# A change to a kernel

A Trainium2 kernel in raw Bass. Each change is traced through the code before it is run; then its result is given, and at the end why.

## The inputs

From the reference program:

~~~python
kernel_name = 'mk_adj_preln_d1_adj_256_38f256'
_drawn_inputs = setup_inputs
def setup_inputs(seed: int = 0):
    np.random.seed(seed)
    _w = jnp.asarray
    def _rec_inputs():
        import jax
        import jax.numpy as jnp
        _gk = jax.random.key(seed)
        x = -0.0005207 + 1.001 * jax.random.normal(jax.random.fold_in(_gk, 1), (8192, 256), jnp.float32)
        _w = (1.0 + jnp.arange(8192, dtype=jnp.float32)) ** -0.5
        _w = _w / _w.mean()
        _pij = jnp.clip(0.000488281 * _w[:, None] * _w[None, :], 0.0, 1.0)
        _a = jax.random.uniform(jax.random.fold_in(_gk, 2), (8192, 8192)) < _pij
        _a = jnp.logical_or(_a, jnp.eye(8192, dtype=bool))
        _af = _a.astype(jnp.float32)
        adj = _af
        return x, adj
    x, adj = _rec_inputs()
    def _L0_gnn_setup():
        import jax, jax.numpy as jnp
        import numpy as np
        N = 8192
        F = 256
        NEG_INF = -9000000000000000.0
        ALPHA = 0.2
        THRESH = 1e-06
        key = jax.random.key(seed)
        k1, k2, k3, k4 = jax.random.split(key, 4)
        x = jax.random.normal(k1, (N, F), jnp.float32)
        h0 = jax.random.normal(k2, (N, F), jnp.float32)
        limit = float(np.sqrt(6.0 / (2 * F + 1)) * 1.414)
        a = jax.random.uniform(k3, (2 * F, 1), jnp.float32, -limit, limit)
        temp = jnp.zeros((5,), jnp.float32)
        adj = jax.random.bernoulli(k4, 0.005, (N, N)).astype(jnp.float32)
        adj = jnp.maximum(adj, jnp.eye(N, dtype=jnp.float32))
        return {'x': x, 'h0': h0, 'a': a, 'temp': temp, 'adj': adj, 'l': 1}
    _L0_gnn_all = _L0_gnn_setup()
    _L0_gnn_in = {k: v for k, v in _L0_gnn_all.items() if k in ('h0', 'a', 'temp', )}
    del _L0_gnn_all
    return {
        "x": x,
        "adj": adj,
        "L0_gnn_h0": _L0_gnn_in["h0"],
        "L0_gnn_a": _L0_gnn_in["a"],
        "L0_gnn_temp": _L0_gnn_in["temp"],
    }
def setup_inputs(seed=0):
    import zlib
    import numpy as np
    out = dict(_drawn_inputs(seed))
    spreads = {'L0_gnn_temp': (0.0, 0.8)}
    factors = {}
    for name, (base, spread) in spreads.items():
        noise = np.random.default_rng([zlib.crc32(name.encode()), seed]).standard_normal(out[name].shape)
        drawn = base * np.exp(spread * noise) if base else spread * noise
        out[name] = jnp.asarray(drawn.astype(out[name].dtype))
    for name, factor in factors.items():
        out[name] = (out[name] * factor).astype(out[name].dtype)
    return out
~~~

## The kernel

This version passes the check below. Parts that the changes do not touch are left out, as marked.

~~~python
import concourse.bass as bass
from concourse import mybir
from contextlib import ExitStack
fp32 = mybir.dt.float32
i32 = mybir.dt.int32
bf16 = mybir.dt.bfloat16
ALU = mybir.AluOpType
ACT = mybir.ActivationFunctionType
AX = mybir.AxisListType
def adj_preln_kernel(nc, x, adj, h0, a, temp, out):
    N, F = x.shape
    P = 128
    NT = N // P
    AUG = F + 8
    COL_F2, COL_F1 = F, F + 1
    GT = 8
    HALF = N // 2
    NG = NT // GT
# ... lines 19 to 21 left out
    CP = N // CW // 2
# ... lines 23 to 30 left out
    NB = N // FW
    EMPTY = float(-2 ** (NB + 8))
    J0 = float(127 * FW - 1)
    OUT = float(2 * N)
# ... lines 35 to 41 left out
    with ctx:
# ... lines 43 to 46 left out
        def sem(name):
            return ctx.enter_context(nc.semaphore(name))
        haug_d = nc.dram_tensor("haug_d", (N, AUG), fp32).ap()
        feat_d = nc.dram_tensor("feat_d", (N, F), fp32).ap()
        f2_d = nc.dram_tensor("f2_d", (NT, P), fp32).ap()
        f3_d = nc.dram_tensor("f3_d", (3, NT, P), bf16).ap()
        dense_d = nc.dram_tensor("dense_d", (N, F), fp32).ap()
        pt_d = nc.dram_tensor("pt_d", (NT, P, N), fp32).ap()
        sc_d = nc.dram_tensor("sc_d", (P, N), fp32).ap()
        ident = sb("ident", [P, P])
        zeros = sb("zeros", [P, P])
        a_row = sb("a_row", [P, 2 * F])
        temp_b = sb("temp_b", [P, 5])
        coe = sb("coe", [P, 5])
        one_m = sb("one_m", [P, 5])
        one_c0 = sb("one_c0", [P, 2])
# ... lines 63 to 73 left out
        SELF = sb("SELF", [P, NT])
# ... lines 75 to 89 left out
        R = sb("R", [P, 6 * CW + 2 * CB * AUG + AUG])
        W2 = sb("W2", [P, 2, N])
# ... lines 92 to 111 left out
        SG = sb("SG", [P, 2, N], bf16)
# ... lines 113 to 158 left out
        IDR = sb("IDR", [P, RING, KR], i32)
        WSR = sb("WSR", [P, RING, KR])
        M24 = sb("M24", [P, K])
        U = sb("U", [P, KR])
        JNKW = sb("JNKW", [P, K])
        JNKV = sb("JNKV", [P, K])
        JNKD = sb("JNKD", [P, KC])
        JNKP = sb("JNKP", [P, KC])
        ZB = sb("ZB", [P, P], bf16)
        IDS = sb("IDS", [P, 2, KR], i32)
        HTS = sb("HTS", [P, 2, AUG])
        FTS = sb("FTS", [P, 2, F])
        SC0 += [FTS[:].rearrange("p u f -> p (u f)")]
        XHO = sb("XHO", [P, 3, 2, F])
        XTS, H0S, OTS = (XHO[:, i] for i in range(3))
        KB = XHO[:, 0:2].rearrange("p a b f -> p a (b f)")
        COLS = XHO[:, 2].rearrange("p a f -> p (a f)")[:, 0:FW // 2].bitcast(bf16)
        HT0 = XHO[:, 2, 1]
        VAL = sb("VAL", [P, K])
        TOP = sb("TOP", [P, K])
        SCR = sb("SCR", [P, 2, K + 1])
        WS = sb("WS", [P, 2, K + 1])
        WQ = sb("WQ", [P, K + 1])
        cnt = sb("cnt", [P, 16])
        msm = sb("msm", [P, 2, 10])
        ksm = sb("ksm", [1, 8])
        back = sb("back", [1, NT])
        ONE_R = sb("ONE_R", [1, NT])
        lkey = sb("lkey", [1, 3, NT])
        st = sb("st", [P, GT, 6])
        mv = sb("mv", [P, 5, GT])
        sm = sb("sm", [P, 2, 6, GT])
        jnk = DG[:, 0].rearrange("p k e -> p (k e)").rearrange("p (b f) -> p b f", f=F)
        f2t = sb("f2t", [NT, P])
        f3t = sb("f3t", [NT, 3, P], bf16)
        f2r = sb("f2r", [NT, P])
        dsm = sb("dsm", [P, 16])
        Zc = sb("Zc", [P, 2 * CP])
        Mc = sb("Mc", [P, 2 * CP])
        Qc = sb("Qc", [P, 2 * CP])
        T0 = sb("T0", [P, F])
        XT, H0T, OT, FT, T2 = XTS[:, 0], H0S[:, 0], OTS[:, 0], FTS[:, 0], FTS[:, 1]
        TP = [pb(f"TP{u}", [P, CW]) for u in range(2)]
        ACCS = [pb(f"ACC{u}", [P, 2 * F])[:, 0:F] for u in range(2)]
        ACC = ACCS[0]
        MISC = pb("MISC", [P, 4 * P])
        OWNB = pb("OWNB", [P, 4 * P])
        ACC0 = OWNB[:, 0:F]
        SPW, MOV, SUMS, SPR = MISC[:, 0:K], MISC[:, 32:32 + K], MISC[:, 64:64 + 2 * KC], MISC[:, 112:112 + K + 2]
        BUILD = [TP[u][:, FW:2 * FW] for u in range(2)]
        TURN = TP[1][:, FW:FW + P]
        KP = [TP[u][:, 0:FW] for u in range(2)]
        class Steps:
            def __init__(self, eng, s, base, per):
                self.eng, self.s, self.base, self.per, self.k = eng, s, base, per, 0
            def mark(self, ins):
                self.k += 1
                ins.then_inc(self.s, 1)
            def need(self):
                self.eng.wait_ge(self.s, self.base + self.k)
            def __call__(self, ins):
                self.mark(ins)
# ... lines 221 to 227 stand in the diff
        x_free = [sem(f"x_free{u}") for u in range(2)]
        var_ready = sem("var_ready")
        sqrt_made = sem("sqrt_made")
        norm_ready = sem("norm_ready")
# ... lines 232 to 238 stand in the diff
        f2_turned = sem("f2_turned")
        f2_copied = sem("f2_copied")
        f2_stored = sem("f2_stored")
        adj_loaded = [[sem(f"adj_loaded{u}{h}") for h in range(2)] for u in range(2)]
        diag_loaded = sem("diag_loaded")
        tri_set = sem("tri_set")
        fold_set = sem("fold_set")
        drop_set = sem("drop_set")
        f2b_loaded = sem("f2b_loaded")
        sg_ready = [[sem(f"sg_ready{u}{h}") for h in range(2)] for u in range(2)]
        folded = sem("folded")
        self_ready = sem("self_ready")
        keys_taken = [sem(f"keys_taken{u}") for u in range(2)]
        mask_loaded = [sem(f"mask_loaded{h}") for h in range(2)]
        mask_ready = sem("mask_ready")
        def half(h):
            return slice(h * HALF, (h + 1) * HALF)
        def at_least(eng, s, v):
            if not (isinstance(v, int) and v <= 0):
                eng.wait_ge(s, v)
        def load_adj(sp, t, u, h):
            sp.dma_start(W2[:, u, half(h)], adj[(t + 1) * P:(t + 2) * P, half(h)]).then_inc(adj_loaded[u][h], 16)
        def signs(act, t, q, u, h):
            act.wait_ge(adj_loaded[u][h], 16 * q + 16)
            nc.scalar.activation(SG[:, u, half(h)], W2[:, u, half(h)], ACT.Sign, scale=2.0 ** 100,
                                 bias=ABOVE[:], accum_out=DEG[:, u, h:h + 1]).then_inc(sg_ready[u][h], 1)
            if h == 0:
                nc.scalar.mul(SDG[:, u], ident[:], DROP[:, bass.ds(t + 1, 1)]).then_inc(self_ready, 1)
        def fold(pe, t, q, u, b0, b1):
            if b0 == 0:
                at_least(pe, keys_taken[u], q)
                nc.tensor.matmul(KP[u], FOLD[:, 0], COLS[:], start=True, stop=False)
            for b in range(b0, b1):
                if b % (NB // 2) == 0:
                    pe.wait_ge(sg_ready[u][b // (NB // 2)], q + 1)
                nc.tensor.matmul(KP[u], FOLD[:, b], SG[:, u, b * FW:(b + 1) * FW], start=False, stop=False)
            if b1 == NB:
                off = pe.value_load(OFFS[0:1, bass.ds(t + 1, 1)], min_val=0, max_val=FW - P)
                pe.wait_ge(self_ready, t + 1)
                nc.tensor.matmul(KP[u], SDG[:, u], PLACE[:, bass.ds(off, FW)], start=False, stop=True).then_inc(folded, 1)
# ... lines 279 to 290 stand in the diff
                    sp.dma_start(W2[:, 1, half(0)], adj[0:P, half(0)]).then_inc(mask_loaded[0], 16)
            sp.dma_start(W2[:, 1, half(1)], adj[0:P, half(1)]).then_inc(mask_loaded[1], 16)
            for h in range(2):
                sp.wait_ge(mask_ready, h + 1)
                load_adj(sp, 1, 1, h)
        def prepare_gpsimd(pool):
            nc.gpsimd.memset(zeros[:], 0.0)
            nc.gpsimd.memset(H[:, :, :, F + 2:AUG], 0.0).then_inc(pads_set, 1)
            nc.gpsimd.memset(R[:, HO + 2 * GT * AUG:], 0.0)
            nc.gpsimd.memset(ONES_K[:], 1.0)
            nc.gpsimd.memset(SLOTW[:], 1.0)
            nc.gpsimd.memset(ABOVE[:], -2.0 ** -27)
            nc.gpsimd.iota(KB[:, 0], pattern=[[1, FW]], base=-FW // 2, channel_multiplier=0, allow_small_or_imprecise_dtypes=True)
            nc.gpsimd.memset(ONE_R[:], 1.0)
            nc.gpsimd.memset(ONESB[:], 1.0)
            nc.gpsimd.memset(ZB[:], 0.0)
            nc.gpsimd.memset(TRI[:], 1.0)
            nc.gpsimd.iota(IOTAE[:], pattern=[[1, P]], base=0, channel_multiplier=0, allow_small_or_imprecise_dtypes=True)
            nc.gpsimd.iota(IOTA1[:], pattern=[[1, P]], base=1, channel_multiplier=0, allow_small_or_imprecise_dtypes=True)
            nc.gpsimd.memset(kcc[:], 0.0)
            nc.gpsimd.memset(DOWN[:], -BIG)
            nc.gpsimd.memset(FLG[:, 0:1], 0.0)
            nc.gpsimd.memset(CTL[:, 0], 1)
            nc.gpsimd.memset(JT[:, 0:1], 0)
            nc.gpsimd.memset(ROWE[:, 0:1], 0.0)
            nc.gpsimd.memset(WE[:, 0:1], 0.0)
            nc.gpsimd.iota(NEGD[:], pattern=[[-1, KC]], base=1, channel_multiplier=0, allow_small_or_imprecise_dtypes=True)
            nc.gpsimd.iota(PIDX[:], pattern=[[0, 1]], base=0, channel_multiplier=1, allow_small_or_imprecise_dtypes=True)
            nc.gpsimd.iota(ED[:, K:K + 1], pattern=[[0, 1]], base=1, channel_multiplier=1, allow_small_or_imprecise_dtypes=True)
            nc.gpsimd.memset(PLACE[:], 0.0)
            for b in range(NB):
                nc.gpsimd.memset(DROP[:, b * FW // P:(b + 1) * FW // P], -2.0 ** (b + 1))
            nc.gpsimd.iota(OFFS[:].rearrange("one (g s) -> one g s", s=FW // P), pattern=[[0, NT * P // FW], [-P, FW // P]], base=FW - P, channel_multiplier=0).then_inc(tri_set, 1)
            pool.wait_ge(tri_set, 1)
            nc.gpsimd.memset(NEGD[:, 0:1], 2.0 ** 20)
            nc.gpsimd.memset(SLOTW[:, 0:1], 0.0)
            nc.gpsimd.memset(SLOTW[:, KC - 1:KC], float(2 - KC))
            nc.gpsimd.affine_select(out=TRI[:], in_=TRI[:], compare_op=ALU.is_gt, fill=0.0, base=0,
                                    pattern=[[1, P]], channel_multiplier=-1)
            nc.gpsimd.iota(back[:], pattern=[[-1, NT]], base=NT, channel_multiplier=0, allow_small_or_imprecise_dtypes=True)
            nc.gpsimd.memset(ident[:], 0.0).then_inc(ident_made, 1)
# ... lines 332 to 357 stand in the diff
                ins.then_inc(h_made, 1)
                act.drain().then_inc(x_free[u], 1)
                if g == 4:
                    act.wait_ge(tri_set, 1)
                    act.wait_ge(drop_set, 1)
                if g in (4, 5):
                    signs(act, 0, 0, 0, g - 4)
# ... lines 365 to 377 stand in the diff
                for b in range(GT):
                    ins = nc.vector.bn_stats(st[:, b, :], X[:, u, b])
                step(ins)
                nc.vector.tensor_tensor(mv[:, 0], st[:, :, 1], st[:, :, 4], ALU.add)
                nc.vector.tensor_tensor(mv[:, 1], st[:, :, 1], st[:, :, 4], ALU.subtract)
                step(nc.vector.tensor_tensor(mv[:, 2], st[:, :, 2], st[:, :, 5], ALU.add))
                nc.vector.tensor_tensor(mv[:, 3], mv[:, 1], mv[:, 1], ALU.mult)
                step(nc.vector.tensor_scalar(mv[:, 4], mv[:, 2], 1.0 / F, EPS, ALU.mult, ALU.add))
                nc.vector.scalar_tensor_tensor(sm[:, u, 0], mv[:, 3], 0.25, mv[:, 4], ALU.mult,
                                               ALU.add).then_inc(var_ready, 1)
            def norm(g):
                u = g % 2
                dve.wait_ge(sqrt_made, g + 1)
                step(nc.vector.reciprocal(sm[:, u, 2], sm[:, u, 1]))
                step(nc.vector.tensor_tensor(sm[:, u, 3], sm[:, u, 2], sm[:, u, 0], ALU.mult))
                step(nc.vector.tensor_tensor(sm[:, u, 2], sm[:, u, 3], sm[:, u, 1], ALU.add))
                step(nc.vector.reciprocal(sm[:, u, 3], sm[:, u, 2]))
                step(nc.vector.tensor_scalar_mul(sm[:, u, 4], sm[:, u, 3], 2.0))
                nc.vector.scalar_tensor_tensor(sm[:, u, 5], mv[:, 0], -0.5, sm[:, u, 4], ALU.mult,
                                               ALU.mult).then_inc(norm_ready, 1)
            def dots(g, b0, b1):
                u = g % 2
                if b0 == 0:
                    dve.wait_ge(h_made, g + 1)
                else:
                    step.need()
                for b in range(b0, b1):
                    for k, (col, w) in enumerate(((COL_F1, a_row[:, 0:F]), (COL_F2, a_row[:, F:2 * F]))):
                        ins = nc.vector.scalar_tensor_tensor(jnk[:, 2 * (b - b0) + k], H[:, u, b, 0:F], 1.0, w, ALU.mult, ALU.mult,
                                                             accum_out=H[:, u, b, col:col + 1])
                if b1 < GT:
                    step.mark(ins)
                else:
                    step(ins)
                    nc.vector.tensor_copy(F1[:, g * GT:(g + 1) * GT], H[:, u, :, COL_F1])
                    nc.vector.tensor_copy(F2[:, g * GT:(g + 1) * GT], H[:, u, :, COL_F2]).then_inc(h_done[u], 1)
            dve.wait_ge(pads_set, 1)
            stats(0)
            dve.wait_ge(ident_made, 2)
            for b in range(NB):
                nc.vector.tensor_scalar_mul(FOLD[:, b], ident[:], float(2 ** (b + 8)))
            nc.vector.tensor_scalar_mul(COLS[:], KB[:, 0], 2.0 ** -8)
# ... lines 420 to 431 stand in the diff
                dots(g, 0, GT // 2)
# ... lines 433 to 439 stand in the diff
                    own(nc.vector.tensor_scalar(SELF2[:], SELF[:], 2 * NEG, -NEG, ALU.mult, ALU.add))
                    nc.vector.tensor_tensor(DROP[:], DROP[:], SELF[:], ALU.mult).then_inc(drop_set, 1)
                    own.end()
            step.end()
            dve.wait_ge(h_done[1], NG // 2)
            step = Steps(dve, self_step, 2, 4)
            step(nc.vector.tensor_tensor(SSELF[:], F1[:], F2[:], ALU.add))
            step(nc.vector.scalar_tensor_tensor(SSELF[:], SSELF[:], ALPHA, SSELF[:], ALU.mult, ALU.max))
            step(nc.vector.tensor_tensor(SSELF[:], SSELF[:], SELF2[:], ALU.min))
            nc.vector.tensor_scalar(HOLD[:], SELF[:], -1.0, 1.0, ALU.mult, ALU.add)
            step(nc.vector.tensor_scalar(SELF2[:], SELF[:], 2.0, float(-N), ALU.mult, ALU.add))
            step.end()
        def feat_steps(step, acc, hrow, invz, rows, coef, t, ft):
            step(nc.vector.tensor_tensor(coef, one_m[:, 2:3], rows, ALU.subtract))
            step(nc.vector.tensor_scalar(t, hrow, coef, None, ALU.mult))
            step(nc.vector.scalar_tensor_tensor(t, acc, invz, t, ALU.mult, ALU.add))
            step(nc.vector.tensor_scalar(ft, t, -THRESH, THRESH, ALU.max, ALU.min))
            return nc.vector.tensor_tensor(ft, t, ft, ALU.subtract)
        f2r_loaded = sem("f2r_loaded")
        f3_made = sem("f3_made")
        built = sem("built")
        sc_made = sem("sc_made")
        sc_leaky = sem("sc_leaky")
        sc_kept = [sem(f"sc_kept{i}") for i in range(NSC)]
        top0_ready = sem("top0_ready")
        ht0_loaded = sem("ht0_loaded")
        scb_loaded = [sem(f"scb_loaded{w}") for w in range(2)]
        sq0_made = sem("sq0_made")
        turned0 = sem("turned0")
        ptb_ready = sem("ptb_ready")
        ptb_kept = [sem(f"ptb_kept{w}") for w in range(2)]
        acc0_ready = sem("acc0_ready")
        feat0_made = sem("feat0_made")
        feat0_kept = sem("feat0_kept")
        NCH = N // FW
        deg_taken = sem("deg_taken")
        lists_kept = sem("lists_kept")
        own_h_loaded = [sem(f"own_h_loaded{u}") for u in range(2)]
        counts_ready = sem("counts_ready")
        sums_made = sem("sums_made")
        ctl_ready = sem("ctl_ready")
        edges_ready = sem("edges_ready")
        spread = sem("spread")
        tail_ready = sem("tail_ready")
        tail_begun = sem("tail_begun")
        gathered = [sem(f"gathered{u}") for u in range(2)]
        parts_ready = sem("parts_ready")
        moved = sem("moved")
        top_ready = sem("top_ready")
        w_made = sem("w_made")
        sums_ready = sem("sums_ready")
        w_spread = sem("w_spread")
        we_made = sem("we_made")
        rw_ready = sem("rw_ready")
        diag_begun = sem("diag_begun")
        diag_ready = sem("diag_ready")
        prod_ready = sem("prod_ready")
        feat_made = sem("feat_made")
        feat_kept = [sem(f"feat_kept{u}") for u in range(2)]
        s1_step = sem("s1_step")
        s2_step = sem("s2_step")
        s3_step = sem("s3_step")
        def turns(eng, body, head, stop, last, between=None):
# ... lines 503 to 517 left out
        def gather_slots(pool, t, g, ids, table, w, arrived, **limit):
            slots = slots_of(pool, t)
            def one(k):
# ... lines 521 to 524 left out
            def some(k):
                for i in range(k, k + KG):
                    one(i)
# ... lines 528 to 551 left out
        def diagonals(act, t, u, weights, begun, done):
            slots = slots_of(act, t)
            def one(k):
                nc.scalar.mul(DG[:, u, k], ident[:], weights[:, k:k + 1])
            first_slots(act, slots, one)
            act.drain().then_inc(begun, 1)
            other_slots(act, slots, one)
# ... lines 559 to 565 left out
        with nc.Block() as block:
            @block.sync
            def _(sp):
                prepare_sync(sp)
                def body(t, q, u, live):
                    if isinstance(t, int) and t == NS - 2:
# ... lines 572 to 574 left out
                        sp.dma_start(F2B, f2_d.rearrange("t p -> (t p)").rearrange("(one n) -> one n", one=1).broadcast_to([P, N])).then_inc(f2b_loaded, 16)
                    if live(2):
# ... lines 577 to 579 left out
                        else:
                            at_least(sp, feat_made, ts - 1)
                        sp.dma_start(HTS[:, us], haug_d[bass.ds(ts * P + P, P), :]).then_inc(own_h_loaded[us], 16)
                    if 0 <= t < NT if isinstance(t, int) else True:
                        at_least(sp, turned0, t - 1)
# ... lines 585 to 592 left out
                    if live(-4):
                        for h in range(2):
                            sp.wait_ge(sg_ready[u][h], q + 2)
                            sp.dma_start(W2[:, u, half(h)], adj[bass.ds(t * P + 5 * P, P), half(h)]).then_inc(adj_loaded[u][h], 16)
                sp.wait_ge(f2_copied, 1)
                sp.dma_start(f2_d, f2t[:]).then_inc(f2_stored, 16)
                for w in range(2):
                    sp.sem_inc(ptb_kept[w], 16)
# ... lines 601 to 612 left out
                for u in range(2):
                    sp.wait_ge(h_stored[u], 16 * (NG // 2))
# ... lines 615 to 634 left out
            def _(act):
                prepare_scalar(act)
                def weights(t, q, u):
                    act.wait_ge(top_ready, t + 1)
                    nc.scalar.activation(WS[:, u], SCR[:, u], ACT.Exp, bias=msm[:, u, 1:2],
# ... lines 640 to 649 left out
                def scores(c0, c1):
                    for c in range(c0, c1):
                        act.wait_ge(built, c + 1)
                        at_least(act, sc_kept[c % NSC], 16 * (c // NSC))
                        nc.scalar.activation(SC0[c % NSC], BUILD[c % 2], ACT.Identity, bias=F1[:, 0:1]).then_inc(sc_made, 1)
                def weigh0(j, n, w):
                    act.wait_ge(scb_loaded[w], 16 * n + 16)
                    nc.scalar.activation(SCB[:, w], SCB[:, w], ACT.Exp, bias=M0[:, 17:18], accum_out=ZB0[:, bass.ds(j, 1)]).then_inc(sq0_made, 1)
# ... lines 658 to 699 left out
            def _(pool):
                prepare_gpsimd(pool)
                def body(t, q, u, live):
                    pool.wait_ge(ctl_ready, t + 1)
                    pool.wait_ge(prod_ready, t + 1)
                    gather_slots(pool, t + 1, G[:, u], IDS[:, u], haug_d, AUG, gathered[u], bounds_check=N - 1, oob_is_err=False)
                    pool.wait_ge(tail_ready, t + 1)
                    pool.sem_inc(tail_begun, 1)
                    gather_tail(pool, G[:, u], IDT[:, u:u + 1], haug_d, AUG, gathered[u], bounds_check=N - 1, oob_is_err=False)
                turns(pool, body, 0, NS - 1, NS)
            @block.tensor
            def _(pe):
                prepare_tensor(pe)
                def build(c0, c1):
                    for c in range(c0, c1):
                        pe.wait_ge(f2r_loaded, 32)
                        at_least(pe, sc_made, c - 1)
# ... lines 717 to 764 left out
                pe.sem_inc(prod_ready, 2)
                for u in range(2):
                    pe.wait_ge(h_done[u], NG // 2)
# ... lines 768 to 786 left out
            def _(dve):
# ... lines 788 to 791 left out
                def body(t, q, u, live):
# ... lines 793 to 797 left out
                    A_ = Steps(dve, s1_step, t * 33 if kk > 16 else t * 29 + 4 * HEAD, per)
                    B_, C_ = (Steps(dve, s_, t_ * n_, n_) for s_, t_, n_ in ((s2_step, tb, 4), (s3_step, tc, 7)))
# ... lines 800 to 802 left out
                    deg, want, n, neq, n_all, D, pre, left, end = (cnt[:, i:i + 1] for i in range(9))
# ... lines 804 to 852 left out
                    if on_c:
                        dve.wait_ge(sums_ready, tc + 1)
                        C_.mark(nc.vector.reciprocal(invz, s[:, 2:3]))
# ... lines 856 to 868 left out
                    if on_c:
                        C_.need()
                        C_.mark(stt(coef, q_z, -0.5, one_m[:, 2:3], ALU.mult, ALU.add))
# ... lines 872 to 881 left out
                    if on:
                        A_.need()
                        tt(TWO[:, 0:kk], E9[:, kk:2 * kk], E9[:, 0:kk], ALU.is_lt)
                        A_.mark(tt(JK[:, 0, 0:2 * kk].rearrange("p (e k) -> p e k", e=2), E9[:, 0:2 * kk].rearrange("p (e k) -> p e k", e=2),
                                   CI[:, 0:kk].rearrange("p (e k) -> p e k", e=1).broadcast_to([P, 2, kk]), ALU.add))
# ... lines 887 to 900 left out
                        dve.wait_ge(prod_ready, tc + 3)
                        C_.mark(stt(T0[:], ACCS[uc], invz, T0[:], ALU.mult, ALU.add))
                    if on_b:
                        dve.wait_ge(w_spread, tb + 1)
                        stt(JNKW[:], IOTAK, kb, SPW, ALU.is_equal, ALU.mult, accum_out=WE[:, cb]).then_inc(we_made, 1)
                    if on:
                        A_.mark(swap(JK[:, 1, 0:2 * kk], TOPR[:, 0:8], JK[:, 0, 0:2 * kk], 0.0))
                        A_.need()
                    if on_c:
                        C_.need()
                        at_least(dve, feat_kept[uc], 16 * qc)
                        C_.mark(ts(FTS[:, uc], T0[:], -THRESH, THRESH, ALU.max, ALU.min))
                    if on:
                        A_.mark(mx(TOPR[:, 8:16], JK[:, 1, 0:2 * kk]))
                        A_.need()
                    if on_c:
                        C_.need()
                        tt(FTS[:, uc], T0[:], FTS[:, uc], ALU.subtract).then_inc(feat_made, 1)
                    if on:
                        if kk > 16:
                            A_.mark(swap(JK[:, 0], TOPR[:, 8:16], JK[:, 1], 0.0))
                            A_.need()
                        if kk > 16:
                            A_(mx(TOPR[:, 16:24], JK[:, 0]))
                        A_(ts(TOP[:], TOPR[:], J0, 0.0, ALU.subtract, ALU.max))
                        A_(stt(VAL[:], TOP[:], 0.0, ONES_K[:], ALU.is_gt, ALU.mult, accum_out=n))
                        A_(stt(neq, n, 2.0, want, ALU.mult, ALU.not_equal))
                        A_.mark(stt(n_all, neq, DENSE, n, ALU.mult, ALU.add))
                        A_.mark(stt(ED[:, 0:K], TOP[:], 1.0 + OUT, VAL[:], ALU.subtract, ALU.mult))
                        A_.need()
                        ts(RC[:], NEGD[:], n_all, 0.0, ALU.add, ALU.max).then_inc(counts_ready, 1)
                        ts(PENM[:, u], VAL[:], 2 * NEG, -NEG, ALU.mult, ALU.add)
                        if on_b:
                            dve.wait_ge(lists_kept, tb + 1)
                        ts(IDS[:, u], ED[:, 0:KR], OUT, None, ALU.add)
                        dve.wait_ge(sums_made, t + 1)
                        A_(stt(JNKD[:], SUMS[:, 0:KC], float(P), SLOTW[:], ALU.is_gt, ALU.mult, accum_out=D))
                        A_.mark(ts(CTL[0:1, col, 0], D[0:1], 1.0, None, ALU.add))
                        A_.mark(stt(JNKP[:, 0:KC - 1], IOTAE[:, 0:KC - 1], D, SUMS[:, KC + 1:2 * KC], ALU.is_equal, ALU.mult, accum_out=pre))
                        ts(FLG[0:1, col], SUMS[0:1, KC - 1:KC], float(P), None, ALU.is_gt)
                        A_.mark(ts(left, n_all, D, 0.0, ALU.subtract, ALU.max))
                        A_.need()
                        dve.sem_inc(ctl_ready, 1)
                        A_.mark(ts(AGE[:], IOTAE[:], pre, None, ALU.is_ge))
                        A_.mark(tt(end, pre, left, ALU.add))
                        A_.mark(tt(ED[:, K + 1:K + 2], pre, D, ALU.subtract))
                        A_.need()
                        stt(RE[:, u], IOTAE[:], end, AGE[:], ALU.is_lt, ALU.mult).then_inc(edges_ready, 1)
                        A_.mark(stt(kcc[:, u:u + 1], D[0:1], 1.0, kcc[:, u:u + 1], ALU.add, ALU.add))
                        ts(MASKD[:, u], IOTAE[:, 0:KR], D, None, ALU.is_lt)
                        A_.need()
                        ts(CTL[0:1, col, 1], kcc[:, u:u + 1], 16.0, None, ALU.mult)
                        dve.wait_ge(spread, t + 1)
                        A_.mark(ts(ke, SPR[:, K + 1:K + 2], -1.0, PIDX[:], ALU.mult, ALU.add))
                        A_.mark(ts(ROWE[:, col], SPR[:, K:K + 1], 0.0, None, ALU.add))
                        A_.need()
                        A_(stt(JNKV[:], IOTAK, ke, SPR[:, 0:K], ALU.is_equal, ALU.mult, accum_out=VE[:]))
                        ts(IDT[:, u:u + 1], VE[:], OUT, None, ALU.add).then_inc(tail_ready, 1)
                        if on_b:
                            dve.wait_ge(rw_ready, tb + 1)
                        ts(RT[:, u], IOTA1[:], ROWE[:, col], None, ALU.is_equal)
                        A_.end()
                    if on_b:
# ... lines 964 to 970 stand in the diff
                    dve.wait_ge(f3_made, 1)
                    tt(f2r[:], f2t[:], f3t[:, 0], ALU.subtract).then_inc(f3_made, 1)
                    dve.wait_ge(f3_made, 2)
                    nc.vector.tensor_copy(f3t[:, 1], f2r[:]).then_inc(f3_made, 1)
# ... lines 975 to 980 stand in the diff
                        stt(SC0[c % NSC], SC0[c % NSC], ALPHA, SC0[c % NSC], ALU.mult, ALU.max).then_inc(sc_leaky, 1)
                        dve.wait_ge(sc_leaky, 2 * c + 1)
                        nc.vector.reduce_max(M0[:, c:c + 1], SC0[c % NSC], AX.X).then_inc(sc_leaky, 1)
                    if c1 == NCH:
                        dve.wait_ge(sc_leaky, 2 * NCH)
                        top0(nc.vector.reduce_max(M0[:, 16:17], M0[:, 0:NCH], AX.X))
                        top0.mark(nc.vector.tensor_scalar_mul(M0[:, 17:18], M0[:, 16:17], -1.0))
                        top0.need()
                        dve.sem_inc(top0_ready, 1)
                for t in range(HEAD):
                    body(t, t // 2, t % 2, lambda l: 0 <= t - l < NS)
                    if t < 2:
                        leak0(t * NCH // 2, (t + 1) * NCH // 2)
                nc.vector.memset(TOPR[:, KL:K], 0.0)
                with dve.Fori(HEAD // 2, NS // 2) as q:
                    for u in range(2):
                        body(2 * q + u, q, u, lambda l: True)
                for t in range(NS - 1, NS + 3):
                    body(t, t // 2, t % 2, lambda l: 0 <= t - l < NS)
                step = Steps(dve, s3_step, NS * 7, 11 + 2 * (NT // 8) + NT // RING)
                dve.wait_ge(lists_kept, NS)
                dve.wait_ge(sq0_made, 2 * NT)
                step.mark(nc.vector.reduce_sum(ZQ[:, 0, 0:1], ZB0[:], AX.X))
                step(nc.vector.reduce_sum(ZQ[:, 0, 1:2], QB0[:], AX.X))
                nc.vector.reciprocal(INVZ[:], ZQ[:, :, 0])
                step(ts(lkey[:, 1], CTL[:, :, 0], 16.0, None, ALU.mult))
                step(tt(ROWS[:], ZQ[:, :, 1], INVZ[:], ALU.mult))
                step(nc.vector.scalar_tensor_tensor(ROWS[:], ROWS[:], 0.5, INVZ[:], ALU.mult, ALU.mult))
                dve.wait_ge(ht0_loaded, 16)
                dve.wait_ge(acc0_ready, 1)
                dve.wait_ge(feat_kept[1], 16 * (NS // 2))
                feat_steps(step, ACC0, HT0, INVZ[:, 0:1], ROWS[:, 0:1], M0[:, 0:1], T0[:], FTS[:, 1]).then_inc(feat0_made, 1)
                for r in range(1, NT // RING):
                    step(tt(lkey[:, 1, RING * r:RING * r + RING], lkey[:, 1, RING * r:RING * r + RING],
                            lkey[:, 1, RING * (r - 1):RING * r], ALU.add))
                nc.vector.tensor_copy(ARR[:], lkey[:, 1])
                step(stt(lkey[:, 0], FLG[:], 0.0, ONE_R[:], ALU.is_gt, ALU.mult, accum_out=ksm[:, 3:4]))
                nc.vector.tensor_copy(COUNT[:], ksm[:, 3:4])
                step(tt(lkey[:, 1], lkey[:, 0], back[:], ALU.mult))
                for i in range(NT // 8):
                    a_, b_ = 1 - i % 2, i % 2
                    step(mx(lkey[:, 2, 8 * i:8 * i + 8], lkey[:, a_]))
                    step(swap(lkey[:, b_], lkey[:, 2, 8 * i:8 * i + 8], lkey[:, a_], 0.0))
                step(ts(lkey[:, 0], lkey[:, 2], -1.0, float(NT), ALU.mult, ALU.add))
                ts(LIST[:], lkey[:, 0], float(NT - 1), None, ALU.min)
                step.end()
        a_loaded = sem("a_loaded")
        ht_loaded = sem("ht_loaded")
        sgn_ready = sem("sgn_ready")
        lr_ready = sem("lr_ready")
        a_free = sem("a_free")
        hb_loaded = [sem(f"hb_loaded{u}") for u in range(2)]
        mm_done = [sem(f"mm_done{u}") for u in range(2)]
        sc_ready = sem("sc_ready")
        att_step = sem("att_step")
        max_ready = sem("max_ready")
        max_parts = sem("max_parts")
        pc_ready = sem("pc_ready")
        sq_done = sem("sq_done")
        tp_done = [sem(f"tp_done{u}") for u in range(2)]
        pt_ready = [sem(f"pt_ready{u}") for u in range(2)]
        pt_stored = [sem(f"pt_stored{u}") for u in range(2)]
# ... lines 1043 to 1066 left out
        def ahead(eng, n, begin, end):
            begin(0, 0)
            with eng.Fori(0, CP - 1) as c2:
                begin(c2, 1)
                end(c2, 0)
                begin(c2 + 1, 0)
                end(c2, 1)
            begin(CP - 1, 1)
            end(CP - 1, 0)
            end(CP - 1, 1)
        with nc.Block() as block:
            @block.sync
            def _(sp):
                def body(n):
                    d = tile_of(sp, n)
                    sp.wait_ge(a_free, n + 1)
                    for c in range(2 * CP):
                        sp.dma_start(A[:, c * CW:(c + 1) * CW], adj[bass.ds(d * P, P), c * CW:(c + 1) * CW]).then_inc(a_loaded, 16)
# ... lines 1085 to 1092 left out
            def _(act):
                act.wait_ge(f2b_loaded, 16)
                act.sem_inc(a_free, 1)
                def body(n):
                    d = tile_of(act, n)
                    for c2 in range(CP):
                        for u in range(2):
                            act.wait_ge(att_step, 2 * (n * CP + c2) + u + 1)
                            act.wait_ge(a_loaded, 2 * CP * (16 * n + 16))
                            nc.scalar.activation(SGD[:, u], chunk(A, c2, u), ACT.Sign, scale=2.0 ** 100, bias=ABOVE[:]).then_inc(sgn_ready, 1)
# ... lines 1103 to 1105 left out
                    def weigh(c2, u):
# ... lines 1107 to 1109 left out
                        nc.scalar.activation(PC[:, u], SC[:, u], ACT.Exp,
# ... lines 1111 to 1118 left out
            def _(dve):
                dve.wait_ge(f2b_loaded, 16)
                for u in range(2):
                    dve.sem_inc(att_step, 1)
                    dve.sem_inc(pt_free[u], 1)
                    dve.sem_inc(pt_ready[u], 1)
                dve.sem_inc(acc_free, 1)
                dve.sem_inc(feat_free, 1)
                def body(n):
# ... lines 1128 to 1137 left out
                    step = Steps(dve, d_step, n * 13, 13)
# ... lines 1139 to 1153 left out
                    step(nc.vector.reciprocal(dsm[:, 3:4], dsm[:, 2:3]))
# ... lines 1155 to 1164 left out
                    dve.sem_inc(acc_free, 1)
                    step.end()
                each_dense(dve, body)
            @block.gpsimd
            def _(pool):
                def body(n):
                    d = tile_of(pool, n)
                    with pool.Fori(0, CP) as c2:
                        for u in range(2):
# ... lines 1174 to 1179 left out
                            pool.sem_inc(pt_free[u], 1)
# ... lines 1181 to 1183 left out
                    pool.sem_inc(feat_free, 1)
                each_dense(pool, body)
            @block.tensor
            def _(pe):
                for u in range(2):
                    pe.sem_inc(mm_done[u], 1)
                    pe.sem_inc(tp_done[u], 1)
                def body(n):
                    pe.wait_ge(acc_free, n + 1)
                    nc.tensor.matmul(ACC, zeros[:], a_row[:, 0:F], start=True, stop=False)
# ... lines 1194 to 1208 left out
                    nc.tensor.matmul(ACC, zeros[:], a_row[:, 0:F], start=False, stop=True).then_inc(acc_ready, 1)
                each_dense(pe, body)
        def out_steps(step, acc, xr, fr, h0r, invz, rows, s, t, o, products=None):
            step(nc.vector.scalar_tensor_tensor(s[:, 0:1], rows, coe[:, 1:2], one_c0[:, 0:1], ALU.mult, ALU.add))
            step(nc.vector.tensor_tensor(s[:, 1:2], s[:, 0:1], coe[:, 3:4], ALU.mult))
            step(nc.vector.tensor_tensor(s[:, 1:2], coe[:, 1:2], s[:, 1:2], ALU.subtract))
            step(nc.vector.tensor_tensor(s[:, 1:2], s[:, 1:2], invz, ALU.mult))
            step(nc.vector.scalar_tensor_tensor(t, fr, s[:, 0:1], xr, ALU.mult, ALU.add))
            step(nc.vector.scalar_tensor_tensor(t, h0r, one_c0[:, 1:2], t, ALU.mult, ALU.add))
# ... lines 1218 to 1251 left out
        S0A, S1A = SELF, SELF2
# ... lines 1253 to 1262 left out
        with nc.Block() as block:
            @block.sync
            def _(sp):
                def body(t, r, v, live):
# ... lines 1267 to 1272 left out
                    if live(3):
                        ts_, rs, vs = ring_earlier(t, r, v, 3)
                        if isinstance(ts_, int) and ts_ == 0:
                            sp.sem_inc(out_kept[vs], 16)
# ... lines 1277 to 1279 left out
                def dense(n):
# ... lines 1281 to 1293 left out
                    sp.sem_inc(own_free, 1)
                def place(n):
# ... lines 1296 to 1298 left out
                    sp.sem_inc(own_free, 1)
                sp.sem_inc(own_free, 1)
# ... lines 1301 to 1323 left out
            def _(pe):
# ... lines 1325 to 1334 left out
                def dense(n):
                    pe.wait_ge(acc2_free, n + 1)
                    nc.tensor.matmul(ACC2, zeros[:], a_row[:, 0:F], start=True, stop=False)
# ... lines 1338 to 1344 left out
                    nc.tensor.matmul(ACC2, zeros[:], a_row[:, 0:F], start=False, stop=True).then_inc(acc2_ready, 1)
                for u in range(2):
                    pe.sem_inc(p2_used[u], 1)
                pe.sem_inc(prod2_ready, RING)
                each_dense(pe, dense)
                nc.tensor.matmul(ACC3, zeros[:], a_row[:, 0:F], start=True, stop=False)
                ring_turns(pe, body, 0, 0)
                nc.tensor.matmul(ACC3, zeros[:], a_row[:, 0:F], start=False, stop=True).then_inc(own_done, 1)
            @block.vector
            def _(dve):
                def coefs():
                    step = Steps(dve, s4_step, 0, 5)
                    nc.vector.memset(SW[:, 0:1], 0.0)
                    step(nc.vector.tensor_scalar(S0A[:], ROWS[:], coe[:, 1:2], one_c0[:, 0:1], ALU.mult, ALU.add))
                    step(nc.vector.tensor_scalar(S1A[:], S0A[:], coe[:, 3:4], -1.0, ALU.mult, ALU.mult))
                    step(nc.vector.scalar_tensor_tensor(S1A[:], S1A[:], coe[:, 1:2], INVZ[:], ALU.add, ALU.mult))
                    step(nc.vector.tensor_tensor(SW[:], S1A[:], SW[:], ALU.mult))
                    step(nc.vector.tensor_tensor(S0A[:], S0A[:], SW[:], ALU.add))
                    step.end()
                def stage(t, v):
                    dve.wait_ge(prod2_ready, t - 3 + RING)
                    nc.vector.tensor_scalar(RWR[:, v], IOTA1[:], ROWE[:, bass.ds(t, 1)], WE[:, bass.ds(t, 1)], ALU.is_equal, ALU.mult)
                    nc.vector.tensor_scalar(IDR[:, v], IDX[:, bass.ds(t, 1)].rearrange("p a k -> p (a k)"), float(N - 1), None, ALU.min)
                    nc.vector.tensor_scalar(IDT[:, v:v + 1], JT[:, bass.ds(t, 1)], float(N - 1), None, ALU.min)
                    nc.vector.tensor_copy(WSR[:, v], WGT[:, bass.ds(t, 1)].rearrange("p a k -> p (a k)")).then_inc(staged, 1)
                def finish(t, r, v):
                    step = Steps(dve, s4_step, t * 2 + 5, 2)
# ... lines 1372 to 1375 left out
                    step.mark(nc.vector.scalar_tensor_tensor(part, H0R[:, v], one_c0[:, 1:2], part, ALU.mult, ALU.add))
                    at_least(dve, out_kept[v], 16 * r)
                    dve.wait_ge(prod2_ready, t + 1 + RING)
                    step.need()
                    if first:
                        dve.sem_inc(out_made, 1)
                    else:
                        nc.vector.scalar_tensor_tensor(OR[:, v], ACCS[v % 2], S1A[:, bass.ds(t, 1)], TR[:, v % 2], ALU.mult, ALU.add).then_inc(out_made, 1)
                    step.end()
# ... lines 1385 to 1393 left out
                def dense(n):
                    d = tile_of(dve, n)
                    step = Steps(dve, e_step, n * 7, 7)
# ... lines 1397 to 1403 left out
                    dve.sem_inc(acc2_free, 1)
                    step.end()
                dve.sem_inc(acc2_free, 1)
                dve.sem_inc(out_made, RING)
# ... lines 1408 to 1410 left out
_INS = ['x', 'adj', 'L0_gnn_h0', 'L0_gnn_a', 'L0_gnn_temp']
# ... lines 1412 to 1429 left out
~~~

## The check

Each version is built for the chip and then run in the instruction-level simulator with its race detector on. The run must end, and the outputs must be finite and agree with the reference within bounds. A version can fail by a data race, a semaphore race, a deadlock, NaN or inf, wrong values, a read of memory that it has not written, or a refusal by the build. The simulator fills memory that was never written with NaN and refuses most reads of bytes that still belong to an earlier tile. The race detector takes semaphore waits and drains, with what follows from them, as order. Queue order serves between TensorE's matmuls and transposes, except in the row-tile case below; on another engine it does not order a compute instruction's write after an earlier compute instruction's read, whatever the distance. It also counts as data races, when nothing orders them, two engines on one PSUM bank and 32-partition quadrant, reads included; two matmuls from different row tiles of one tiling mode into one bank and quadrant; and two Pool instructions in which different Q7 cores both read or both write the same 16 partitions, the cores being counted from each operand's start partition. A wait on an engine's compute instruction covers its earlier compute instructions. Most reads of SBUF or PSUM bytes last written under another tensor's name are refused, padding included.

## Change 1, to the kernel above

~~~diff
--- before.py
+++ after.py
@@ -221,7 +221,8 @@
                 self.need()
             def end(self):
                 assert self.k == self.per, self.k
-        consts_loaded = sem("consts_loaded")
+        row_loaded = sem("row_loaded")
+        temp_loaded = sem("temp_loaded")
         ident_made = sem("ident_made")
         exp_made = sem("exp_made")
         x_loaded = [sem(f"x_loaded{u}") for u in range(2)]
@@ -232,7 +233,6 @@
         h_made = sem("h_made")
         h_done = [sem(f"h_done{u}") for u in range(2)]
         h_stored = [sem(f"h_stored{u}") for u in range(2)]
-        h_free = [sem(f"h_free{u}") for u in range(2)]
         pads_set = sem("pads_set")
         prep_step = sem("prep_step")
         self_step = sem("self_step")
@@ -279,12 +279,13 @@
         x_g = x.rearrange("(g b p) f -> g p b f", b=GT, p=P)
         haug_g = haug_d.rearrange("(g b p) f -> g p b f", b=GT, p=P)
         def prepare_sync(sp):
-            sp.dma_start(SELF[:], adj.rearrange("a b -> (a b)")[0:N * N:N + 1].rearrange("(t p) -> p t", p=P), allow_slow_non_contiguous=True).then_inc(diag_loaded, 16)
-            sp.dma_start(a_row[:], a.rearrange("f one -> one f").broadcast_to([P, 2 * F])).then_inc(consts_loaded, 16)
-            sp.dma_start(temp_b[:], temp.rearrange("(one k) -> one k", one=1).broadcast_to([P, 5])).then_inc(consts_loaded, 16)
             for g in range(NG):
-                sp.wait_ge(x_free[g % 2], g // 2 + 1)
+                at_least(sp, x_free[g % 2], g // 2)
                 sp.dma_start(X[:, g % 2], x_g[g]).then_inc(x_loaded[g % 2], 16)
+                if g == 1:
+                    sp.dma_start(a_row[:], a.rearrange("f one -> one f").broadcast_to([P, 2 * F])).then_inc(row_loaded, 16)
+                    sp.dma_start(temp_b[:], temp.rearrange("(one k) -> one k", one=1).broadcast_to([P, 5])).then_inc(temp_loaded, 16)
+                    sp.dma_start(SELF[:], adj.rearrange("a b -> (a b)")[0:N * N:N + 1].rearrange("(t p) -> p t", p=P), allow_slow_non_contiguous=True).then_inc(diag_loaded, 16)
                 if g in (3, 4):
                     load_adj(sp, 0, 0, g - 3)
                 if g == 5:
@@ -332,26 +333,17 @@
             pool.wait_ge(ident_made, 1)
             nc.gpsimd.affine_select(out=ident[:], in_=ident[:], compare_op=ALU.not_equal, fill=1.0, base=0,
                                     pattern=[[-1, P]], channel_multiplier=1).then_inc(ident_made, 1)
-            for u in range(2):
-                pool.sem_inc(h_free[u], 1)
             with pool.Fori(0, NG // 2) as q:
                 for u in range(2):
                     pool.wait_ge(h_done[u], q + 1)
                     pool.dma_start(haug_g[bass.ds(2 * q + u, 1)].rearrange("g p b f -> (g p) b f"), H[:, u]).then_inc(h_stored[u], 16)
-                for u in range(2):
-                    pool.wait_ge(h_stored[u], 16 * q + 16)
-                    pool.sem_inc(h_free[u], 1)
         def prepare_scalar(act):
-            act.wait_ge(consts_loaded, 32)
-            nc.scalar.activation(coe[:], temp_b[:], ACT.Exp, scale=-1.0).then_inc(exp_made, 1)
-            for u in range(2):
-                act.sem_inc(x_free[u], 1)
             for g in range(NG):
                 u = g % 2
                 act.wait_ge(var_ready, g + 1)
                 nc.scalar.activation(sm[:, u, 1], sm[:, u, 0], ACT.Sqrt).then_inc(sqrt_made, 1)
                 act.wait_ge(norm_ready, g + 1)
-                act.wait_ge(h_free[u], g // 2 + 1)
+                at_least(act, h_stored[u], 16 * (g // 2))
                 for b in range(GT):
                     ins = nc.scalar.activation(H[:, u, b, 0:F], X[:, u, b], ACT.Relu,
                                                bias=sm[:, u, 5, b:b + 1], scale=sm[:, u, 4, b:b + 1])
@@ -365,13 +357,15 @@
                 if g >= 6:
                     act.wait_ge(mask_loaded[g - 6], 16)
                     nc.scalar.activation(MASK0[g - 6], W2[:, 1, half(g - 6)], ACT.Sign, scale=2.0 ** 100, bias=ABOVE[:]).then_inc(mask_ready, 1)
+            act.wait_ge(temp_loaded, 16)
+            nc.scalar.activation(coe[:], temp_b[:], ACT.Exp, scale=-1.0).then_inc(exp_made, 1)
         def prepare_tensor(pe):
             pe.wait_ge(ident_made, 2)
             pe.wait_ge(tri_set, 1)
             pe.wait_ge(fold_set, 1)
             fold(pe, 0, 0, 0, 0, NB)
         def prepare_vector(dve):
-            step = Steps(dve, prep_step, 0, 4 + 10 * NG)
+            step = Steps(dve, prep_step, 0, 10 * NG)
             def stats(g):
                 u = g % 2
                 dve.wait_ge(x_loaded[u], 16 * (g // 2) + 16)
@@ -420,12 +414,7 @@
             nc.vector.tensor_scalar_mul(BIGI[:], ident[:], BIG)
             nc.vector.tensor_scalar_mul(PLACE[:, FW - P:FW], ident[:], 2.0 ** 8).then_inc(fold_set, 1)
             norm(0)
-            dve.wait_ge(exp_made, 1)
-            step(nc.vector.tensor_scalar_add(one_m[:], coe[:], 1.0))
-            step(nc.vector.reciprocal(coe[:], one_m[:]))
-            step(nc.vector.tensor_scalar(one_m[:], coe[:], -1.0, 1.0, ALU.mult, ALU.add))
-            nc.vector.tensor_tensor(one_c0[:, 0:1], one_m[:, 1:2], coe[:, 0:1], ALU.mult)
-            step(nc.vector.tensor_tensor(one_c0[:, 1:2], one_m[:, 1:2], one_m[:, 0:1], ALU.mult))
+            dve.wait_ge(row_loaded, 16)
             for g in range(NG):
                 if g + 1 < NG:
                     stats(g + 1)
@@ -433,7 +422,7 @@
                 if g + 1 < NG:
                     norm(g + 1)
                 dots(g, GT // 2, GT)
-                if g == 0:
+                if g == 2:
                     own = Steps(dve, self_step, 0, 2)
                     dve.wait_ge(diag_loaded, 16)
                     own(nc.vector.tensor_scalar(SELF[:], SELF[:], 0.0, None, ALU.is_gt))
@@ -964,7 +953,16 @@
                         B_.end()
                     if on_c:
                         C_.end()
-                top0 = Steps(dve, self_step, 6, 2)
+                top0 = Steps(dve, self_step, 10, 2)
+                def gates():
+                    step = Steps(dve, self_step, 6, 4)
+                    dve.wait_ge(exp_made, 1)
+                    step(nc.vector.tensor_scalar_add(one_m[:], coe[:], 1.0))
+                    step(nc.vector.reciprocal(coe[:], one_m[:]))
+                    step(nc.vector.tensor_scalar(one_m[:], coe[:], -1.0, 1.0, ALU.mult, ALU.add))
+                    nc.vector.tensor_tensor(one_c0[:, 0:1], one_m[:, 1:2], coe[:, 0:1], ALU.mult)
+                    step(nc.vector.tensor_tensor(one_c0[:, 1:2], one_m[:, 1:2], one_m[:, 0:1], ALU.mult))
+                    step.end()
                 def split_f2():
                     dve.wait_ge(f2_copied, 1)
                     nc.vector.tensor_copy(f3t[:, 0], f2t[:]).then_inc(f3_made, 1)
@@ -975,6 +973,7 @@
                     dve.wait_ge(f3_made, 3)
                     tt(f3t[:, 2], f2r[:], f3t[:, 1], ALU.subtract).then_inc(f3_made, 1)
                 split_f2()
+                gates()
                 def leak0(c0, c1):
                     for c in range(c0, c1):
                         dve.wait_ge(sc_made, c + 1)
~~~

### Trace

1. The diff in order.
- `consts_loaded` splits into `row_loaded` and `temp_loaded`.
- `h_free` is deleted.
- In `prepare_sync`, the `a_row`, `temp_b` and `SELF` loads move after the X load of g = 1. The X wait becomes `at_least(sp, x_free[g % 2], g // 2)`.
- In `prepare_gpsimd`, the seeding of `h_free` and the Pool waits on `h_stored` go.
- In `prepare_scalar`, the `x_free` seeds go, H waits on `h_stored` directly, and the Exp into `coe` moves to the end.
- `prep_step` loses 4. `dve.wait_ge(row_loaded, 16)` replaces the `exp_made` wait and the gate steps.
- The `own` block moves from g = 0 to g = 2.
- `gates()` takes `self_step` base 6, per 4. `top0` moves to base 10.

2. X slots. For g = 0 and 1, `at_least` gets 0 and emits no wait. Nothing has used X yet. For g = 2 the wait is `x_free[0]` >= 1, met by the ACT drain after group 0. For g = 7 it is `x_free[1]` >= 3, met after group 5. The old form was one seed plus one, so each value is the same shifted by one. Does the drain also cover the DVE reads by `bn_stats`? ACT waited `var_ready` >= g+1, which the DVE raises after those reads. On `x_loaded[0]`, the second DMA is issued only after group 0 was consumed, so its increments cannot meet the first wait.

3. Constants. `dots` reads `a_row`; `dve.wait_ge(row_loaded, 16)` stands before the group loop. `row_loaded` has one DMA and full count 16, so it proves that the data landed. `temp_b` is read by the Exp after `act.wait_ge(temp_loaded, 16)`, also one DMA. SP issues both after X(1) with no wait, so DVE cannot block it.

4. Step counts. `stats` has 3 calls, `norm` has 5, `dots` has 2: 10 per group, 80 for NG = 8, equal to `10 * NG`. The removed gate steps also separated `norm(0)` from `stats(1)`. Can `stats(1)` write `mv[:, 0]` while the last instruction of `norm(0)` reads it? `stats(1)` first issues eight `bn_stats` into `st`, then `step(ins)` waits on the last. That wait covers the earlier read, so `mv` is safe. The `st` reads of `stats(0)` were covered by its own steps.

5. `own` at g = 2. It waits `diag_loaded` >= 16, and SP issues that DMA during g = 1. Two `own(...)` calls match per 2, then DROP raises `drop_set`. ACT needs `drop_set` at g = 4, after its `h_made` of group 4. DVE reaches the `own` block after `dots(2, ...)`, needing only ACT groups up to 3. No cycle. The later Steps at base 2 still finds `self_step` at 2 and brings it to 6.

6. `gates()`. It waits `exp_made` >= 1, which ACT raises after its eighth group and the mask signs. DVE has finished preparation by then. The steps are add, reciprocal, tensor_scalar and the second `one_c0` product: 4, taking `self_step` from 6 to 10. `top0` base 10 fits. The first printed DVE reader of `one_m` is in stage C of `body`, called after `gates()`. The waited steps keep the scalar column `one_m` from being read stale.

7. H slots. For g = 2 ACT waits `h_stored[0]` >= 16 before overwriting H[:, 0]. For g = 7 it waits `h_stored[1]` >= 48. Pool issues the next store on the same semaphore only after `h_done[u]`, which follows `h_made`, which follows that ACT wait. The increments of two stores therefore cannot mix. The DVE columns F and F+1 are ordered by `h_made`. Inside the preparation the rewrite holds.

8. What else did the removed Pool wait order? The old loop had `pool.wait_ge(h_stored[u], 16 * q + 16)`, up to 64 for both u, before Pool left it. Now Pool leaves after issuing the stores of groups 6 and 7 (q = 3). ACT's largest wait is 48. The landing of those two stores in `haug_d` is therefore waited on only by SP: `sp.wait_ge(h_stored[u], 16 * (NG // 2))`.

9. The next reader is on Pool: `gather_slots(pool, t + 1, G[:, u], IDS[:, u], haug_d, ...)`. At t = 0 the printed waits are `ctl_ready` >= 1 and `prod_ready` >= 1. The second is met by `pe.sem_inc(prod_ready, 2)`, which precedes even the PE wait on `h_done`. `ctl_ready` comes from DVE `body(0)`. Does queue order help? The Trainium skill's DMA page says that two DMAs through one queue or engine are not ordered, and that the issuer must wait on the first one's semaphore. Sharing the Pool queue closes nothing.

10. Does `ctl_ready` carry SP's wait indirectly? DVE `body(0)` visibly needs `sums_made` >= 1. `on_b` and `on_c` are off at t = 0, so `lists_kept` and the stage-C waits do not apply. The own row load into `HTS`, issued after SP's `h_stored` wait, is under `live(2)`, so it starts with t = 2. The mask data for index 0 and index 1 come from `prepare_sync`, before that wait. DVE `split_f2` needs `f2_copied`, which precedes it too. Index 2 of the adjacency is the first from behind the wait, and `fold` for index 0 needs none of it. `h_done` says that H was filled, not that its last stores have landed.

11. Lines 601 to 612 and 717 to 764 are left out, and so are the PE body's interleaving and the inside of `gather_slots`. A chain such as `f2r_loaded` raised behind SP's wait, or a fold of index 2 ahead of the sums of index 0, could order the gather. No printed line shows one.

12. The same gap may reach SBUF. `memset(R[:, HO + 2 * GT * AUG:])` suggests that H lies in R. Whether G shares R is in omitted lines. If it does, the gather also writes bytes that a pending store is reading.

13. Weighing. Counts, bases and the moved loads hold, and no deadlock appears. The open place is the DRAM read-after-write on `haug_d`: the stores of groups 6 and 7 against the first gathers, formerly ordered by the deleted Pool wait and now by nothing printed. Since the detector counts order rather than time, long separation would not hide it. The forecast is a data race, with doubt left only by a possible chain through SP in unprinted lines.

Verdict before the run: it fails with a data race (chance of passing: 36 in 100).

### Result

The version failed with a data race.

~~~text
RaceCondition: Single-core race (core 0)
READ(haug_d) without proper synchronization with prior op WRITE(haug_d) that updates h_stored1 to 64, but this READ only waited on h_stored1 >= 48. Both are SDMA packets (numbered per (queue, engine) ring, over the whole run, in the order their producers registered them): prior is packets on SWDGE queue 0 (qPoolDynamic) engines 0,1,2,3,4,5,6,7,8,9,10,11,12,13,14,15 (#7 on engine 0); current is packet #8 on SWDGE queue 0 (qPoolDynamic) engine 0: one is a single packet on engine 0 and the other is sprayed over several engines, of which that one is not known to move, alone, the bytes both touch,  [cut]
Prior Instruction I-1383 :  PL DMACopy out=[dt.float32@haug_d_set:R[Pool_tmp_1381][[264, 128], [33792, 8], [1, 264]], R64[Pool_bcreg1_lo:Pool_bcreg1_hi]] in=[dt.float32@R_set+6208:[[10632, 128], [264, 8], [1, 264]], R64[Pool_bcreg1_lo:Pool_bcreg1_hi]] queue=qPoolDynamic mode=Copy oob_is_err=True cce_op=AluOpType.bypass single_packet=False ant_dge_precooked=False  update:S[h_stored1]+=16
Current Instruction I-1416 :  PL DMACopy out=[dt.float32@R_set:[[10632, 128], [1, 264]]] in=[dt.float32@haug_d_set:[[264, 8192], [1, 264]], dt.int32@IDS_set:[[32, 128], [1, 1]], R[Pool_val_8191_1414]] queue=qPoolDynamic mode=Copy oob_is_err=False cce_op=AluOpType.bypass single_packet=False ant_dge_precooked=False  update:S[gathered0]+=16
~~~

## Trying a fix

Steps 8 and 9 found this fault. The cut message's prior WRITE is Pool's group 7 store, raising `h_stored1` to 64; its READ is the first slot gather, covered only to 48. Pool must wait for 64 on both semaphores after its store loop, before any gather.

~~~diff
--- before.py
+++ after.py
@@ -338,4 +338,6 @@
                     pool.wait_ge(h_done[u], q + 1)
                     pool.dma_start(haug_g[bass.ds(2 * q + u, 1)].rearrange("g p b f -> (g p) b f"), H[:, u]).then_inc(h_stored[u], 16)
+            for u in range(2):
+                pool.wait_ge(h_stored[u], 16 * (NG // 2))
         def prepare_scalar(act):
             for g in range(NG):
~~~

With NG = 8 both waits ask for 64, the full count of four stores, so `haug_d` has landed and H has been read before Pool issues a gather. The stores need only `h_done`, already waited on, so no cycle appears. The direct ACT waits and the freed-up loop stay. The remaining risk is a second fault that this one hid, likely in unprinted readers of the moved constants or steps. Chance of passing: 87 in 100.

The patched version passed the check.

The run confirms that Pool waits to 64 on both semaphores close the reported race, and that no other fault shows in the check; the patched version was not run on a chip. The patch cures the fault. It gives up only the overlap of the last stores' landing with what Pool does before its first gather. The per-slot waits stay deleted, and the moved loads stay. SP's readers already have their own wait on `h_stored`.

## Why change 1 failed

The deciding rule is on the Trainium skill's DMA page: sharing an engine or queue does not order a DMA that reads bytes behind the earlier DMA that wrote them; the earlier one's full completion count must be waited for before the reader is issued. In this check the wait may stand on the issuer or reach it through other waits. Before the change, `pool.wait_ge(h_stored[u], 16 * q + 16)` in the last turn of the Pool loop supplied that wait, although it stood there to free H. A chip has no such order either, so a gather could read stale rows of `haug_d`; whether it would do so in practice was not tried on a chip.

The trace in hindsight. Steps 8 and 9 decided it and hold. Steps 10 and 11 rested on left-out lines; the result settles that no chain through SP orders the gather that the message names. Step 12's doubt is partly settled: the message places both the store's source and the gather's destination in `R_set`, but their overlap is not shown, and the patched version's Pool wait to 64 would order it anyway.

To carry over. When a per-buffer free semaphore is replaced by a direct wait in the next writer, list everything the removed wait ordered, including later DMA reads of the stored DRAM tensor, and check that the last stores' full count is still waited on before them.
